# A change to a kernel

A Trainium2 kernel in raw Bass. Each change is traced through the code before it is run; then its result is given, and at the end why.

## The inputs

The reference program's inputs, by name, type and shape:

~~~text
x: float32 [8192, 64]
adj: float32 [8192, 8192]
L0_gnn_u: float32 [8192, 64]
L1_gnn_W: float32 [128, 64]
L1_gnn_b: float32 [64]
L2_gnn_W: float32 [64, 64]
L3_gnn_W: float32 [64, 128]
~~~

## The kernel

This version passes the check below. Parts that the changes do not touch are left out, as marked.

~~~python
from contextlib import ExitStack
import concourse.bass as bass
from concourse import mybir
N = 8192
F = 64
P = 128
TILES = N // P
ROWS = 16
LAST = ROWS - 1
TPR = TILES // ROWS
COLS = TPR * P
FEATS = TPR * F
UNIT = TPR * COLS
RING = 12
QUARTERS = 4
HEAD = 4
QUARTER = 32
LAYERS = 4
P_DROP = 0.1
LN_EPS = 1e-5
L2_EPS = 1e-12
LEAST_DEGREE = 2.0 ** -100
SINGLES = [list(range(LAST, b, -1)) for b in range(ROWS)]
PE_SUMS = [SINGLES[b][1:7 - b] for b in range(6)] + [[]] * (ROWS - 6)
DVE_SUMS = [[g for g in SINGLES[b] + list(range(b)) if g not in PE_SUMS[b]] for b in range(ROWS)]
FIRST_A = (((3, 1), (1, 1)), ((3, 2), (2, 1)), ((3, 3), (2, 2)))
FIRST_C = (((0, 0), (1, 0)), ((3, 0), (2, 0)))
SECOND_D = (((1, 0), (0, 0)), ((2, 0), (3, 0)), ((1, 1), (3, 1)), ((2, 1), (3, 2)), ((2, 2), (3, 3)))
def upper(job):
    return LAST - 1 - job[0], LAST - job[1]
def lower(job):
    return job
HEAD_PLACE = {2: upper, 3: lower}
GROUPS_AFTER = {b: [] for b in range(HEAD, ROWS)}
# ... lines 35 to 40 left out
FINAL_ROWS = [0, 1, 14, 13, 12] + list(range(2, 12))
GROUPS = [qr for b in range(HEAD, ROWS) for qr in GROUPS_AFTER[b]] + [(3, r) for r in FINAL_ROWS]
def group_sources(quad, r):
    return [g for g in range(4 * quad, 4 * quad + 4) if g > r]
ORDER = (list(range(ROWS)), list(range(LAST, -1, -1)), list(range(ROWS)),
         [0, 1, 15, 14, 13, 12] + list(range(2, 12)))
def rank(layer, b):
    return layer * ROWS + ORDER[layer].index(b)
PARTS = ([(1, b) for b in range(LAST)] + [(2, b) for b in range(LAST - 1, -1, -1)] +
         [(3, b) for b in range(LAST)])
TURNS_LATE = {4: [0], 5: [1, 2], 6: [3, 4]} | {b: [b - 2] for b in range(7, ROWS)}
TURNS = ([(1, b) for b in (14, 13, 12, 11, 15, 10, 9, 8, 7, 6, 5, 4, 3, 2, 1, 0)] +
        [(3, b) for b in range(ROWS)])
BANK_UP = {13: 0, 12: 2, 11: 4, 14: 3, 10: 1}
for b in range(9, -1, -1):
    BANK_UP[b] = BANK_UP[b + 5]
BANK_DOWN = {3: 0, 1: 3, 2: 2, 0: 4} | {b: (1, 0, 2)[(b - HEAD) % 3] for b in range(HEAD, ROWS)}
LATE_GROUP = sum(len(GROUPS_AFTER[b]) for b in range(HEAD, LAST))
LATE_BANKS = (BANK_DOWN[LAST - 2], BANK_DOWN[LAST - 1], 3, 4)
def group_bank(n):
    return 3 + n % 2 if n < LATE_GROUP else LATE_BANKS[(n - LATE_GROUP) % 4]
def group_waited_for(n):
    return max((m for m in range(n) if group_bank(m) == group_bank(n)), default=None)
# ... lines 64 to 76 left out
LOADS = loads_in_order()
RING_LOADS = [key for key in LOADS if key[0] != "diag"]
PLACE = {key: n for n, key in enumerate(RING_LOADS)}
DIAGS = {key: n for n, key in enumerate(key for key in LOADS if key[0] == "diag")}
def units_let_go():
    out = list(RING_LOADS)
    for phase in (2, 3):
        at = PLACE[(phase, *HEAD_PLACE[phase](FIRST_A[0][0]))]
        ended = [(phase, *HEAD_PLACE[phase](job)) for step in SECOND_D for job in step]
        out[at:at + len(ended)] = ended
    return out
FREED = {key: n for n, key in enumerate(units_let_go())}
SUMMED = {key: n for n, key in enumerate((1, b, g) for b in range(ROWS) for g in DVE_SUMS[b])}
PROLOGUE = (3, 2, 1, 0)
ADDED = [1, 3, 2, 0] + list(range(HEAD, ROWS))
USED = [b for b in ADDED if b > 0]
def gnn_stack(nc, x_in, u_in, stream_in, w1_in, b1_in, w2_in, w3_in, x_out):
    fp32 = mybir.dt.float32
    ALU = mybir.AluOpType
    ACT = mybir.ActivationFunctionType
    X = mybir.AxisListType.X
    ctx = ExitStack()
    with ctx:
        def sbuf(name, shape):
            return ctx.enter_context(nc.sbuf_tensor(name, shape, fp32))
        def psum(name, shape):
            return ctx.enter_context(nc.psum_tensor(name, shape, fp32))
        def sem(name):
            return ctx.enter_context(nc.semaphore(name))
# ... lines 106 to 112 left out
        row_sum = sbuf("row_sum", [P, UNIT])
        row_total = [sbuf(f"row_total{i}", [P, 2 * COLS]) for i in range(2)]
        z_sb = sbuf("z_sb", [P, FEATS])
        centred = sbuf("centred", [P, FEATS])
        squares = sbuf("squares", [P, FEATS])
        scaled = [sbuf(f"scaled{i}", [P, FEATS]) for i in range(2)]
        ident = sbuf("ident", [P, P])
# ... lines 120 to 122 left out
        below = sbuf("below", [P, LAYERS, F])
        bias = sbuf("bias", [P, F])
# ... lines 125 to 134 left out
        deg_rsqrt = sbuf("deg_rsqrt", [P, TILES])
        acc = [psum(f"acc{i}", [P, COLS]) for i in range(5)]
        Z = psum("Z", [P, FEATS])
        HT = psum("HT", [P, 2 * P])
        DEG = psum("DEG", [P, COLS])
        xu_loaded = [sem(f"xu_loaded{q}") for q in range(QUARTERS)]
        weights_loaded = sem("weights_loaded")
# ... lines 142 to 155 left out
        group_folded = sem("group_folded")
        last_copied = sem("last_copied")
        last_zeroed = sem("last_zeroed")
        z_done = sem("z_done")
        z_taken = sem("z_taken")
        total_ready = sem("total_ready")
        totals_counted = sem("totals_counted")
# ... lines 163 to 165 left out
        hT_done = sem("hT_done")
# ... lines 167 to 175 left out
        def own(buf, b):
            return buf[:, b * FEATS:(b + 1) * FEATS]
        def own_y(b, half=None):
            rows = slice(0, P) if half is None else slice(half * F, (half + 1) * F)
            return y[rows, b * COLS:(b + 1) * COLS]
        def half_of(bank, half):
            return acc[bank][half * F:(half + 1) * F, :]
        def by_tile(ap):
            return ap.rearrange("p (t f) -> p t f", f=F)
        def of_row(buf, b):
            return buf[:, b * TPR:(b + 1) * TPR]
        def source_tile(buf, k):
            return buf[:, k * COLS:(k + 1) * COLS]
        def slot(key):
            return ring[PLACE[key] % RING]
        def loaded(key):
            return unit_loaded[PLACE[key] % RING], 16 * (PLACE[key] // RING + 1)
        def diag_slot(phase, b):
            return diag[DIAGS["diag", phase, b] % 2]
        def diag_arrived(phase, b):
            n = DIAGS["diag", phase, b]
            return diag_loaded[n % 2], 16 * (n // 2 + 1)
        def freed(key):
            return unit_freed, FREED[key] + 1
        def diag_let_go(phase, b):
            return diag_freed, DIAGS["diag", phase, b] + 1
        def state(layer, b):
            return h_ready, 1 + PROLOGUE.index(b // TPR) if layer == 0 else QUARTERS + rank(layer - 1, b) + 1
        def crossing(unit):
            return (unit[:, 0:3 * (COLS + P)].rearrange("p (k c) -> p k c", k=3)[:, :, 0:P],
                    unit[:, 3 * (COLS + P):UNIT])
        def kept(b):
            at = ADDED.index(b) % 4 * COLS
            return (row_sum[:, at:at + 3 * P].rearrange("p (k c) -> p k c", k=3), row_sum[:, at + 3 * P:at + COLS])
        def diag_unit(b):
            return slot((3, b, b)) if b < HEAD else diag_slot(3, b)
        def diag_unit_arrived(b):
            return loaded((3, b, b)) if b < HEAD else diag_arrived(3, b)
        def plus_one(b):
            return diag_plus_one, ROWS + ADDED.index(b) + 1
        def restored(b):
            return diag_restored, ADDED.index(b) + 1
        def gathered(layer, b):
            place = ORDER[layer].index(b) + 1
            return (sums_ready, place) if layer == 1 else (y_copied, place + layer // 2 * ROWS)
        @block.sync
        def _(sp):
            quarter = TILES * F // QUARTERS
            for q in PROLOGUE:
                part = slice(q * quarter, (q + 1) * quarter)
                sp.dma_start(x[:, part], x_in[:, part]).then_inc(xu_loaded[q], 16)
                sp.dma_start(u[:, part], u_in[:, part]).then_inc(xu_loaded[q], 16)
            for key in LOADS:
                if key[0] == "diag":
                    n = DIAGS[key]
                    if n >= 2:
                        sp.wait_ge(diag_freed, n - 1)
                    sp.dma_start(diag[n % 2][:, :], stream_in[key[2], key[2]]).then_inc(diag_loaded[n % 2], 16)
                else:
                    n = PLACE[key]
                    if n >= RING:
                        before = RING_LOADS[n - RING]
                        sp.wait_ge(*freed(before))
                        if before in SUMMED:
                            sp.wait_ge(unit_summed, SUMMED[before] + 1)
                    sp.dma_start(ring[n % RING][:, :],
                                 stream_in[key[1], key[2]]).then_inc(unit_loaded[n % RING], 16)
        @block.gpsimd
        def _(gp):
            nc.gpsimd.memset(own_y(LAST, 1), 0.0).then_inc(gp_step, 1)
            gp.wait_ge(gp_step, 1)
            nc.gpsimd.memset(ident[:, :], 0.0)
            nc.gpsimd.memset(picker[:, :], 0.0)
            nc.gpsimd.memset(chosen[:, :], 0.0)
            nc.gpsimd.memset(below[:, 0, :], 0.0).then_inc(gp_step, 1)
            gp.wait_ge(gp_step, 2)
            nc.gpsimd.memset(picker[:, F - 1:F], 1.0)
            nc.gpsimd.affine_select(out=ident[:, :], in_=ident[:, :], compare_op=ALU.not_equal, fill=1.0,
                                    base=0, pattern=[[-1, P]], channel_multiplier=1)
            nc.gpsimd.affine_select(out=below[:, 0, :], in_=below[:, 0, :], compare_op=ALU.not_equal,
                                    fill=1.0, base=0, pattern=[[-1, F]],
                                    channel_multiplier=1).then_inc(gp_step, 1)
            gp.wait_ge(gp_step, 3)
            for quarter in range(4):
                nc.gpsimd.affine_select(out=chosen[:, :], in_=chosen[:, :], compare_op=ALU.not_equal, fill=1.0,
                                        base=-QUARTER * quarter, pattern=[[-1, ROWS]],
                                        channel_multiplier=1).then_inc(gp_step, 1)
                gp.wait_ge(gp_step, 4 + quarter)
            nc.gpsimd.affine_select(out=below[:, 0, :], in_=below[:, 0, :], compare_op=ALU.not_equal,
                                    fill=1.0, base=-F, pattern=[[-1, F]],
                                    channel_multiplier=1).then_inc(consts_ready, 1)
            gp.wait_ge(z_done, rank(1, LAST) + 1)
            nc.gpsimd.memset(own_y(LAST, 1), 0.0).then_inc(last_zeroed, 1)
        @block.scalar
        def _(act):
            act.dma_start(below[0:F, 1, :], w1_in[F:2 * F, :]).then_inc(weights_loaded, 16)
            act.dma_start(below[F:2 * F, 1, :], w1_in[0:F, :]).then_inc(weights_loaded, 16)
            act.dma_start(below[0:F, 2, :], w2_in).then_inc(weights_loaded, 16)
            act.dma_start(below[F:2 * F, 2, :], w2_in).then_inc(weights_loaded, 16)
            act.dma_start(below[0:F, 3, :], w3_in[F:2 * F, :]).then_inc(weights_loaded, 16)
            act.dma_start(below[F:2 * F, 3, :], w3_in[0:F, :]).then_inc(weights_loaded, 16)
            act.dma_start(bias[:, :], b1_in.to_broadcast([P, F])).then_inc(weights_loaded, 16)
            roots = 0
            def root(out, in_):
                nonlocal roots
                roots += 1
                act.wait_ge(root_asked, roots)
                nc.scalar.activation(out, in_, ACT.Sqrt).then_inc(root_done, 1)
            def norm_root():
                root(rooted[:, 0:TPR], to_root[:, 0:TPR])
            def degree_root():
                root(deg_rooted[:, :], deg_to_root[:, :])
            def copy_y(b, bank, half):
                nc.scalar.copy(own_y(b, 0), half_of(bank, half)).then_inc(y_copied, 1)
            def copy_y_both(b, low, high):
                nc.scalar.copy(own_y(b, 0), half_of(low, 0))
                nc.scalar.copy(own_y(b, 1), half_of(high, 1)).then_inc(y_copied, 1)
            def copy_part(layer, b, bank, half):
                nc.scalar.copy(own_y(b, 1 if layer == 2 else 0), half_of(bank, half)).then_inc(part_copied, 1)
            def copy_hT(layer, b):
                act.wait_ge(hT_done, TURNS.index((layer, b)) + 1)
                by_parity = own_y(b, 1).rearrange("p (k l n) -> p l k n", k=2, l=2)
                for parity in range(2):
                    turned = HT[parity * F:(parity + 1) * F, :].rearrange("p (k n) -> p k n", k=2)
                    done = nc.scalar.copy(by_parity[:, parity], turned)
                done.then_inc(hT_copied, 1)
            def keep_diag(b):
                act.wait_ge(*diag_unit_arrived(b))
                n = ADDED.index(b)
                if n == 0:
                    act.wait_ge(total_ready, ROWS)
                if n >= 4:
                    act.wait_ge(*restored(ADDED[n - 4]))
                (three, last), (to_three, to_last) = crossing(diag_unit(b)), kept(b)
                nc.scalar.copy(to_three, three)
                nc.scalar.copy(to_last, last).then_inc(diag_kept, 1)
            def restore_diag(b):
                if b == 0:
                    act.wait_ge(head_done, 4 + 1)
                else:
                    act.wait_ge(diag_used, ROWS + USED.index(b) + 1)
                (three, last), (to_three, to_last) = kept(b), crossing(diag_unit(b))
                nc.scalar.copy(to_three, three)
                nc.scalar.copy(to_last, last).then_inc(diag_restored, 1)
            for _ in PROLOGUE:
                root(rooted[:, :], to_root[:, :])
            for b in range(ROWS):
                if b > 0:
                    norm_root()
                if b == LAST:
                    act.wait_ge(totals_counted, ROWS // 2)
                    nc.scalar.copy(degree_rows[:, :], DEG[:, :]).then_inc(deg_copied, 1)
                    degree_root()
                    copy_hT(1, 14)
                    copy_hT(1, 13)
                if b > 0:
                    act.wait_ge(*diag_let_go(1, b - 1))
                    act.wait_ge(z_done, rank(0, b - 1) + 1)
                    copy_part(1, b - 1, (b - 1) % 2, 1)
                if b == LAST:
# ... lines 336 to 346 left out
            act.wait_ge(*diag_let_go(1, LAST))
            nc.scalar.copy(own_y(LAST, 0), half_of(1, 0)).then_inc(last_copied, 1)
            copy_hT(1, LAST)
            for _ in range(4):
# ... lines 351 to 364 left out
            norm_root()
            for b in range(LAST - 1 - HEAD, -1, -1):
                if b < LAST - 1 - HEAD:
                    act.wait_ge(z_done, rank(1, b + 1) + 1)
                    copy_part(2, b + 1, BANK_UP[b + 1], 0)
                    norm_root()
                    norm_root()
                copy_hT(1, b)
                if b == 0:
                    for r in ADDED[:HEAD]:
                        keep_diag(r)
            act.wait_ge(z_done, rank(1, 0) + 1)
            copy_part(2, 0, BANK_UP[0], 0)
            norm_root()
# ... lines 379 to 400 left out
            for b in range(HEAD, ROWS):
# ... lines 402 to 404 left out
                if b > HEAD:
                    act.wait_ge(*diag_let_go(3, b - 1))
                    copy_part(3, b - 1, BANK_DOWN[b - 1], 1)
                act.wait_ge(diag_used, ROWS + USED.index(b) + 1)
                copy_y(b, BANK_DOWN[b], 0)
                restore_diag(b)
                norm_root()
            copy_hT(3, 14)
            copy_hT(3, 15)
            act.wait_ge(*diag_let_go(3, LAST))
            nc.scalar.copy(own_y(LAST, 0), half_of(BANK_DOWN[LAST], 0)).then_inc(last_copied, 1)
            for b in ORDER[3]:
                act.wait_ge(h_ready, QUARTERS + rank(3, b) + 1)
                act.dma_start(x_out[:, b * FEATS:(b + 1) * FEATS], own(x, b)).then_inc(out_stored, 16)
            act.wait_ge(out_stored, 16 * ROWS)
        @block.tensor
        def _(pe):
            def mm(bank, half, layer, J, moving, start, stop):
                return nc.tensor.matmul(half_of(bank, half), h[layer % 2][:, J], moving, start=start, stop=stop)
            def await_unit(key, *layers):
                pe.wait_ge(*loaded(key))
                for layer in layers:
                    pe.wait_ge(*state(layer, key[2]))
            def alone(key, layer, low, high, first, last_low, last_high):
                for k in (0, 2):
                    J = key[2] * TPR + k
                    mm(low, 0, layer, J, source_tile(slot(key), k), first and k == 0, last_low and k == 2)
                    done = mm(high, 1, layer, J + 1, source_tile(slot(key), k + 1),
                              first and k == 0, last_high and k == 2)
                done.then_inc(unit_freed, 1)
            def both(key, layer, bank, first, first_next, last, last_next):
                for k in range(TPR):
                    J = key[2] * TPR + k
                    mm(bank, 0, layer, J, source_tile(slot(key), k), first and k == 0, last and k == TPR - 1)
                    done = mm(bank, 1, layer + 1, J, source_tile(slot(key), k),
                              first_next and k == 0, last_next and k == TPR - 1)
                done.then_inc(unit_freed, 1)
            def both_at_once(key, bank, first, last):
                for k in range(TPR):
                    J = key[2] * TPR + k
                    done = nc.tensor.matmul(acc[bank][:, :], states[:, J * 2 * F:(J + 1) * 2 * F],
                                            source_tile(slot(key), k), start=first and k == 0,
                                            stop=last and k == TPR - 1)
                done.then_inc(unit_freed, 1)
            def finish(layer, b):
                n = rank(layer, b)
                if layer < 3:
                    pe.wait_ge(*gathered(layer, b))
                elif b == LAST:
                    pe.wait_ge(sums_ready, ROWS + 1)
                else:
                    pe.wait_ge(group_folded, GROUPS.index((3, b)) + 1)
                if layer % 2:
                    pe.wait_ge(hT_copied, TURNS.index((layer, b)) + 1)
                if layer == 2 and b == LAST:
                    pe.wait_ge(last_zeroed, 1)
                if n >= 1:
                    pe.wait_ge(z_taken, n)
                for t in range(TPR):
                    mm_z = nc.tensor.matmul(Z[:, t * F:(t + 1) * F], own_y(b)[:, t * P:(t + 1) * P], below[:, layer, :],
                                            start=True, stop=True)
                mm_z.then_inc(z_done, 1)
            def pick(b):
                return picker[:, F - 1 - b:F - 1 - b + QUARTER]
            def count_unit(key):
                for k in range(TPR):
                    nc.tensor.matmul(DEG[k * QUARTER:(k + 1) * QUARTER, :], pick(key[1]), source_tile(slot(key), k),
                                     start=key == (1, 0, PE_SUMS[0][0]), stop=False)
            def count_totals(b):
                pe.wait_ge(total_ready, b + 1)
                for half in range(2):
                    for r in (b - 1, b):
                        quarter = r % 2 * 2 + half
                        mm_d = nc.tensor.matmul(DEG[quarter * QUARTER:(quarter + 1) * QUARTER, :], pick(r),
                                                row_total[r % 2][:, half * COLS:(half + 1) * COLS],
                                                start=False, stop=b == LAST)
                mm_d.then_inc(totals_counted, 1)
            def turn_degrees():
                pe.wait_ge(deg_copied, 1)
                for t in range(TPR):
                    mm_d = nc.tensor.matmul(HT[:, t * ROWS:(t + 1) * ROWS], degree_rows[:, t * P:(t + 1) * P],
                                            chosen[:, :], start=True, stop=True)
                mm_d.then_inc(deg_turned, 1)
            def turn_own(layer, b):
                n = TURNS.index((layer, b))
                pe.wait_ge(scaled_ready, n + 1)
                if n >= 1:
                    pe.wait_ge(hT_copied, n)
                else:
                    pe.wait_ge(deg_taken, 1)
                for k in range(2):
                    columns = slice(k * P, (k + 1) * P)
                    mm_t = nc.tensor.transpose(HT[:, columns], scaled[n % 2][:, columns], ident[:, :])
                mm_t.then_inc(hT_done, 1)
            def head_first(phase, step, behind=None):
                banks = BANK_UP if phase == 2 else BANK_DOWN
                for k in range(TPR):
                    for half, job in enumerate(step):
                        b, g = HEAD_PLACE[phase](job)
                        key = (phase, b, g)
                        if k == 0:
                            await_unit(key, phase - 1)
                            if b == g:
                                pe.wait_ge(*plus_one(b))
                        done = mm(banks[b], half, phase - 1, g * TPR + k, source_tile(slot(key), k),
                                  k == 0 and job[1] == min(job[0], 1), k == TPR - 1 and job[1] == 0)
                        if k == TPR - 1 and job[1] == 0:
                            done.then_inc(head_done, 1)
                        elif k == TPR - 1 and b == g:
                            done.then_inc(diag_used, 1)
                    if k == 1 and behind is not None:
                        behind()
            def head_second(phase, step, behind=None):
                banks = BANK_UP if phase == 2 else BANK_DOWN
                for k in range(TPR):
                    for half, job in enumerate(step):
                        b, g = HEAD_PLACE[phase](job)
                        key = (phase, b, g)
                        if k == 0:
                            await_unit(key, phase)
                            if b == g:
                                pe.wait_ge(*restored(b))
                        done = mm(banks[b], half, phase, g * TPR + k, source_tile(slot(key), k),
                                  k == 0 and job[1] == 0, k == TPR - 1 and job[1] == job[0])
                        if k == TPR - 1:
                            done.then_inc(unit_freed, 1)
                    if k == 1 and behind is not None:
                        behind()
            def await_group_bank(n):
                before = group_waited_for(n)
                if before is not None:
                    pe.wait_ge(group_folded, before + 1)
                elif n < LATE_GROUP:
                    pe.wait_ge(part_copied, PARTS.index((3, 1)) + 1)
                else:
                    r = LAST - 2 + LATE_BANKS.index(group_bank(n))
                    pe.wait_ge(*gathered(2, r))
                    pe.wait_ge(part_copied, PARTS.index((3, r)) + 1)
            pe.wait_ge(consts_ready, 1)
            for b in range(ROWS):
# ... lines 545 to 547 left out
                for i, g in enumerate(SINGLES[b]):
# ... lines 549 to 552 left out
                    if i == min(1, LAST - 1 - b) and b > 0 and b % 2 == 0:
                        count_totals(b - 1)
                    if i == 0 and b > 0:
                        finish(0, b - 1)
                if b >= 2:
                    pe.wait_ge(part_copied, PARTS.index((1, b - 2)) + 1)
                for g in range(b - 1):
                    await_unit((1, b, g), 0, 1)
                    both((1, b, g), 0, low, b == LAST and g == 0, g == 0, False, False)
                    if b == LAST and g == 0:
                        finish(0, b - 1)
                    if b == LAST and g == 10:
                        count_totals(LAST)
                    if b == LAST and g == 11:
# ... lines 567 to 570 left out
                if b == 0:
                    for k in (0, 2):
                        mm(low, 0, 0, k, source_tile(diag_slot(1, b), k), False, k == 2)
                        done = mm(high, 1, 0, k + 1, source_tile(diag_slot(1, b), k + 1), False, k == 2)
                    done.then_inc(diag_used, 1)
                else:
                    pe.wait_ge(diag_plus_one, b)
# ... lines 578 to 582 left out
                    used.then_inc(diag_used, 1)
                    done.then_inc(diag_freed, 1)
                    if b == LAST:
                        turn_own(1, 12)
                    await_unit((1, b, b - 1), 0, 1)
                    both((1, b, b - 1), 0, low, False, b == 1, True, False)
            turn_own(1, 11)
            pe.wait_ge(weights_loaded, 7 * 16)
            pe.wait_ge(part_copied, PARTS.index((1, 14)) + 1)
            head_first(2, FIRST_A[0], behind=lambda: finish(0, LAST))
            head_first(2, FIRST_A[1])
# ... lines 594 to 596 left out
            for k in (0, 1):
                J = LAST * TPR + k
                mm(1, 1, 1, J, source_tile(diag_slot(1, LAST), k), False, k == 1)
                done = mm(1, 0, 1, J + 2, source_tile(diag_slot(1, LAST), k + 2), k == 0, k == 1)
            done.then_inc(diag_freed, 1)
            turn_own(1, LAST)
            head_first(2, FIRST_C[0], behind=lambda: finish(1, LAST))
# ... lines 604 to 609 left out
            for b in range(LAST - 1 - HEAD, -1, -1):
                pe.wait_ge(*gathered(1, b + 5))
                if b + 5 < LAST:
                    pe.wait_ge(part_copied, PARTS.index((2, b + 5)) + 1)
                sources = list(range(LAST, b, -1))
                for i, g in enumerate(sources):
                    await_unit((2, b, g), 1, 2)
                    both_at_once((2, b, g), BANK_UP[b], g == LAST, g == b + 1)
                    if i == 0 and b < LAST - 1 - HEAD:
                        finish(1, b + 1)
                    if i == 2:
                        turn_own(1, b)
            pe.wait_ge(part_copied, PARTS.index((2, 1)) + 1)
            head_first(3, FIRST_A[0], behind=lambda: finish(1, 0))
            head_first(3, FIRST_A[1])
# ... lines 625 to 631 left out
            head_second(3, SECOND_D[3])
            head_second(3, SECOND_D[4])
            unfinished = []
            for b in range(HEAD, ROWS):
                bank = BANK_DOWN[b]
                if b == HEAD:
                    pe.wait_ge(*gathered(1, 0))
                    pe.wait_ge(part_copied, PARTS.index((2, 0)) + 1)
                else:
                    held = {5: 3, 6: 2}.get(b, b - 3)
                    pe.wait_ge(*gathered(2, held))
                    pe.wait_ge(part_copied, PARTS.index((3, held)) + 1)
                turns = TURNS_LATE[b]
                for i, g in enumerate(range(b - 1)):
                    await_unit((3, b, g), 2, 3)
                    both_at_once((3, b, g), bank, i == 0, False)
                    if unfinished:
                        finish(2, unfinished.pop())
                    if i < len(turns):
                        turn_own(3, turns[i])
                await_unit((3, b, b - 1), 2, 3)
                both_at_once((3, b, b - 1), bank, False, False)
                pe.wait_ge(*diag_arrived(3, b))
# ... lines 655 to 663 left out
                if b > HEAD:
                    done.then_inc(diag_freed, 1)
                unfinished.append(b)
                for quad, r in GROUPS_AFTER[b]:
# ... lines 668 to 670 left out
                    for g in sources:
                        await_unit((4, r, g), 3)
                        alone((4, r, g), 3, group_bank(n), group_bank(n), g == sources[0],
                              g == sources[-1], g == sources[-1])
                        if unfinished:
                            finish(2, unfinished.pop())
            ended = []
            for place, r in enumerate(FINAL_ROWS):
                if place == 2:
                    pe.wait_ge(*gathered(2, LAST))
                    pe.wait_ge(*restored(LAST))
                    bank = BANK_DOWN[LAST]
                    for k in (0, 1):
                        J = LAST * TPR + k
                        mm(bank, 1, 3, J, source_tile(diag_slot(3, LAST), k), False, k == 1)
                        done = mm(bank, 0, 3, J + 2, source_tile(diag_slot(3, LAST), k + 2), k == 0, k == 1)
                    done.then_inc(diag_freed, 1)
                    finish(3, ended.pop())
                    ended.append(LAST)
# ... lines 690 to 692 left out
                for i, g in enumerate(sources):
# ... lines 694 to 696 left out
                    if place < 2:
                        if i == 1:
                            turn_own(3, 14 + place)
                    if ended:
                        finish(3, ended.pop())
                ended.append(r)
            finish(3, ended.pop())
        @block.vector
        def _(dve):
            steps = 0
            roots = 0
            def chain(instruction):
                nonlocal steps
                steps += 1
                instruction.then_inc(dve_step, 1)
                dve.wait_ge(dve_step, steps)
            def spread(ap):
                return ap.unsqueeze(2).to_broadcast([P, ap.shape[1], F])
            def ask_root(out, in_, scale, offset):
                nonlocal roots
                roots += 1
                nc.vector.tensor_scalar(out, in_, scale, offset, ALU.mult, ALU.add).then_inc(root_asked, 1)
            def ask_root_of(out, in_, least):
                nonlocal roots
                roots += 1
                nc.vector.tensor_scalar(out, in_, least, None, ALU.max).then_inc(root_asked, 1)
            def layer_norm(xs, cen, sq, n, meanwhile=None):
                m, v = mean[:, 0:n], inverse[:, 0:n]
                chain(nc.vector.tensor_reduce(m, by_tile(xs), X, ALU.add))
                chain(nc.vector.scalar_tensor_tensor(out=by_tile(cen), in0=spread(m), scalar=-1.0 / F,
                                                     in1=by_tile(xs), op0=ALU.mult, op1=ALU.add))
                chain(nc.vector.tensor_tensor(sq, cen, cen, ALU.mult))
                chain(nc.vector.tensor_reduce(v, by_tile(sq), X, ALU.add))
                ask_root(to_root[:, 0:n], v, 1.0 / F, LN_EPS)
                if meanwhile is not None:
                    meanwhile()
                dve.wait_ge(root_done, roots)
                chain(nc.vector.reciprocal(v, rooted[:, 0:n]))
            def prologue(q):
# ... lines 736 to 738 left out
                n = TILES // QUARTERS
                dve.wait_ge(xu_loaded[q], 32)
                layer_norm(x[:, part], cen, sq, n)
                chain(nc.vector.tensor_scalar(inverse[:, 0:n], inverse[:, 0:n], 1.0 / (1.0 - P_DROP), None, ALU.mult))
# ... lines 743 to 747 left out
            def take_z(layer, b):
                dve.wait_ge(z_done, rank(layer, b) + 1)
                return Z[:, :]
            def z_read(layer, b, instruction):
                n = rank(layer, b)
                instruction.then_inc(z_taken, 1)
                dve.wait_ge(z_taken, n + 1)
            def scaled_z(layer, b, scales):
                z = take_z(layer, b)
                z_read(layer, b, nc.vector.tensor_tensor(by_tile(z_sb[:, :]), by_tile(z), spread(of_row(scales, b)),
                                                         ALU.mult))
            def next_states(layer, b, scale=None, meanwhile=None):
                xs, v = own(x, b), inverse[:, 0:TPR]
                layer_norm(xs, centred[:, :], squares[:, :], TPR, meanwhile)
                if scale is not None:
                    chain(nc.vector.tensor_tensor(v, v, scale, ALU.mult))
                nc.vector.scalar_tensor_tensor(out=h[(layer + 1) % 2][:, b * TPR:(b + 1) * TPR],
                                               in0=by_tile(centred[:, :]),
                                               scalar=0.0, in1=spread(v), op0=ALU.max,
                                               op1=ALU.mult).then_inc(h_ready, 1)
                dve.wait_ge(*state(layer + 1, b))
            def end_layer_0(b):
                z = take_z(0, b)
                z_read(0, b, nc.vector.tensor_tensor(own(x, b), z, own(x, b), ALU.add))
                next_states(0, b)
            def gather_1(b):
# ... lines 774 to 777 left out
                elif b > LAST - 1 - HEAD:
                    dve.wait_ge(head_done, {14: 1, 13: 2, 12: 4, 11: 3}[b])
                    dve.wait_ge(part_copied, PARTS.index((1, b)) + 1)
                    fresh, put_by = half_of(BANK_UP[b], {14: 0, 13: 1, 12: 1, 11: 0}[b]), own_y(b, 0)
                else:
# ... lines 783 to 802 left out
            def end_layer_2(b):
                scaled_z(2, b, deg_rsqrt)
                chain(nc.vector.tensor_tensor(own(x, b), z_sb[:, :], own(x, b), ALU.add))
                next_states(2, b)
            def end_layer_3(b):
                scaled_z(3, b, deg_inverse)
                nc.vector.tensor_tensor(own(x, b), z_sb[:, :], own(x, b), ALU.add).then_inc(h_ready, 1)
                dve.wait_ge(h_ready, QUARTERS + rank(3, b) + 1)
            def sum_unit(key, count):
                dve.wait_ge(*loaded(key))
                before = row_sum[:, :] if count > 1 else slot(count_first)[:, :]
                nc.vector.tensor_tensor(row_sum[:, :], before, slot(key)[:, :],
                                        ALU.add).then_inc(unit_summed, 1 if count > 1 else 2)
                dve.wait_ge(unit_summed, SUMMED[key] + 1)
            def sum_diag(b):
                dve.wait_ge(*diag_arrived(1, b))
                chain(nc.vector.tensor_tensor(row_sum[:, :], row_sum[:, :], diag_slot(1, b)[:, :], ALU.add))
            def fold(b):
                if b >= 2:
                    dve.wait_ge(totals_counted, b // 2)
                nc.vector.tensor_tensor(row_total[b % 2][:, :], row_sum[:, 0:2 * COLS], row_sum[:, 2 * COLS:4 * COLS],
                                        ALU.add).then_inc(total_ready, 1)
                dve.wait_ge(total_ready, b + 1)
            def add_one(b):
                three, last = crossing(diag_slot(1, b))
                dve.wait_ge(diag_used, b + 1)
                chain(nc.vector.tensor_tensor(three, three, ident[:, :].unsqueeze(1).to_broadcast([P, 3, P]), ALU.add))
                nc.vector.tensor_tensor(last, last, ident[:, :], ALU.add).then_inc(diag_plus_one, 1)
            def add_one_again(b):
                three, last = crossing(diag_unit(b))
                dve.wait_ge(*diag_unit_arrived(b))
                dve.wait_ge(diag_kept, ADDED.index(b) + 1)
                chain(nc.vector.tensor_tensor(three, three, ident[:, :].unsqueeze(1).to_broadcast([P, 3, P]), ALU.add))
                nc.vector.tensor_tensor(last, last, ident[:, :], ALU.add).then_inc(diag_plus_one, 1)
            def degrees():
                dve.wait_ge(deg_turned, 1)
                nc.vector.tensor_scalar(degree[:, :].rearrange("p (b t) -> p t b", t=TPR),
                                        HT[:, 0:TILES].rearrange("p (t b) -> p t b", t=TPR),
                                        1.0, None, ALU.add).then_inc(deg_taken, 1)
                dve.wait_ge(deg_taken, 1)
                chain(nc.vector.tensor_scalar(deg_clipped[:, :], degree[:, :], 1.0, None, ALU.max))
                ask_root_of(deg_to_root[:, :], degree[:, :], LEAST_DEGREE)
            def degree_factors():
                chain(nc.vector.reciprocal(deg_clipped_inverse[:, :], deg_clipped[:, :]))
                chain(nc.vector.reciprocal(deg_inverse[:, :], degree[:, :]))
                dve.wait_ge(root_done, roots)
                chain(nc.vector.reciprocal(deg_rsqrt[:, :], deg_rooted[:, :]))
                chain(nc.vector.scalar_tensor_tensor(out=deg_rsqrt[:, :], in0=degree[:, :], scalar=0.0,
                                                     in1=deg_rsqrt[:, :], op0=ALU.is_gt, op1=ALU.mult))
            def scale_own(layer, b):
                n = TURNS.index((layer, b))
                if n >= 2:
                    dve.wait_ge(hT_done, n - 1)
                nc.vector.tensor_tensor(by_tile(scaled[n % 2][:, :]), h[layer % 2][:, b * TPR:(b + 1) * TPR],
                                        spread(of_row(deg_clipped if layer == 1 else degree, b)),
                                        ALU.mult).then_inc(scaled_ready, 1)
            def fold_group(quad, r):
                n = GROUPS.index((quad, r))
                dve.wait_ge(*freed((4, r, group_sources(quad, r)[-1])))
                dve.wait_ge(part_copied, PARTS.index((3, r)) + 1)
                bank = group_bank(n)
                chain(nc.vector.tensor_tensor(own_y(r, 0), half_of(bank, 0), own_y(r, 0), ALU.add))
                nc.vector.tensor_tensor(own_y(r, 0), half_of(bank, 1), own_y(r, 0), ALU.add).then_inc(group_folded, 1)
                dve.wait_ge(group_folded, n + 1)
            def gather_last():
                dve.wait_ge(*diag_let_go(3, LAST))
                bank = BANK_DOWN[LAST]
                dve.wait_ge(last_copied, 2)
                nc.vector.tensor_tensor(own_y(LAST, 0), half_of(bank, 1), own_y(LAST, 0),
                                        ALU.add).then_inc(sums_ready, 1)
# ... lines 873 to 930 left out
def kernel(x, adj, L0_gnn_u, L1_gnn_W, L1_gnn_b, L2_gnn_W, L3_gnn_W):
# ... lines 932 to 946 left out
    args = [nc.dram_tensor(name, v.shape, mybir.dt.from_np(v.dtype), kind="ExternalInput").ap()
            for name, v in arrays.items()]
    out = nc.dram_tensor("x_out", (P, TILES * F), mybir.dt.float32, kind="ExternalOutput").ap()
# ... lines 950 to 953 left out
~~~

## The check

Each version is built for the chip and then run in the instruction-level simulator with its race detector on. The run must end, and the outputs must be finite and agree with the reference within bounds. A version can fail by a data race, a semaphore race, a deadlock, NaN or inf, wrong values, a read of memory that it has not written, or a refusal by the build. The simulator fills memory that was never written with NaN and refuses most reads of bytes that still belong to an earlier tile.

## Change 1, to the kernel above

~~~diff
--- before.py
+++ after.py
@@ -21,7 +21,7 @@
 L2_EPS = 1e-12
 LEAST_DEGREE = 2.0 ** -100
 SINGLES = [list(range(LAST, b, -1)) for b in range(ROWS)]
-PE_SUMS = [SINGLES[b][1:7 - b] for b in range(6)] + [[]] * (ROWS - 6)
+PE_SUMS = [SINGLES[0][:8]] + [SINGLES[b][1:7 - b] for b in range(1, 6)] + [[]] * (ROWS - 6)
 DVE_SUMS = [[g for g in SINGLES[b] + list(range(b)) if g not in PE_SUMS[b]] for b in range(ROWS)]
 FIRST_A = (((3, 1), (1, 1)), ((3, 2), (2, 1)), ((3, 3), (2, 2)))
 FIRST_C = (((0, 0), (1, 0)), ((3, 0), (2, 0)))
@@ -87,7 +87,10 @@
     return out
 FREED = {key: n for n, key in enumerate(units_let_go())}
 SUMMED = {key: n for n, key in enumerate((1, b, g) for b in range(ROWS) for g in DVE_SUMS[b])}
+PRODUCTS = ([(0, b) for b in range(LAST)] + [(1, b) for b in range(LAST - 1 - HEAD, 0, -1)] +
+            [(2, b) for b in range(HEAD, ROWS)] + [(3, 0)] + [(3, b) for b in range(2, 11)])
 PROLOGUE = (3, 2, 1, 0)
+WEIGHTS_ROW = 11
 ADDED = [1, 3, 2, 0] + list(range(HEAD, ROWS))
 USED = [b for b in ADDED if b > 0]
 def gnn_stack(nc, x_in, u_in, stream_in, w1_in, b1_in, w2_in, w3_in, x_out):
@@ -113,6 +116,7 @@
         row_sum = sbuf("row_sum", [P, UNIT])
         row_total = [sbuf(f"row_total{i}", [P, 2 * COLS]) for i in range(2)]
         z_sb = sbuf("z_sb", [P, FEATS])
+        product = sbuf("product", [P, 2 * P])
         centred = sbuf("centred", [P, FEATS])
         squares = sbuf("squares", [P, FEATS])
         scaled = [sbuf(f"scaled{i}", [P, FEATS]) for i in range(2)]
@@ -156,6 +160,8 @@
         group_folded = sem("group_folded")
         last_copied = sem("last_copied")
         last_zeroed = sem("last_zeroed")
+        product_done = sem("product_done")
+        product_copied = sem("product_copied")
         z_done = sem("z_done")
         z_taken = sem("z_taken")
         total_ready = sem("total_ready")
@@ -180,6 +186,8 @@
             return y[rows, b * COLS:(b + 1) * COLS]
         def half_of(bank, half):
             return acc[bank][half * F:(half + 1) * F, :]
+        def product_bank(layer):
+            return HT if layer == 0 else DEG
         def by_tile(ap):
             return ap.rearrange("p (t f) -> p t f", f=F)
         def of_row(buf, b):
@@ -221,11 +229,12 @@
         @block.sync
         def _(sp):
             quarter = TILES * F // QUARTERS
-            for q in PROLOGUE:
-                part = slice(q * quarter, (q + 1) * quarter)
-                sp.dma_start(x[:, part], x_in[:, part]).then_inc(xu_loaded[q], 16)
-                sp.dma_start(u[:, part], u_in[:, part]).then_inc(xu_loaded[q], 16)
-            for key in LOADS:
+            for place, key in enumerate(LOADS):
+                if place < QUARTERS:
+                    q = PROLOGUE[place]
+                    part = slice(q * quarter, (q + 1) * quarter)
+                    sp.dma_start(x[:, part], x_in[:, part]).then_inc(xu_loaded[q], 16)
+                    sp.dma_start(u[:, part], u_in[:, part]).then_inc(xu_loaded[q], 16)
                 if key[0] == "diag":
                     n = DIAGS[key]
                     if n >= 2:
@@ -268,13 +277,6 @@
             nc.gpsimd.memset(own_y(LAST, 1), 0.0).then_inc(last_zeroed, 1)
         @block.scalar
         def _(act):
-            act.dma_start(below[0:F, 1, :], w1_in[F:2 * F, :]).then_inc(weights_loaded, 16)
-            act.dma_start(below[F:2 * F, 1, :], w1_in[0:F, :]).then_inc(weights_loaded, 16)
-            act.dma_start(below[0:F, 2, :], w2_in).then_inc(weights_loaded, 16)
-            act.dma_start(below[F:2 * F, 2, :], w2_in).then_inc(weights_loaded, 16)
-            act.dma_start(below[0:F, 3, :], w3_in[F:2 * F, :]).then_inc(weights_loaded, 16)
-            act.dma_start(below[F:2 * F, 3, :], w3_in[0:F, :]).then_inc(weights_loaded, 16)
-            act.dma_start(bias[:, :], b1_in.to_broadcast([P, F])).then_inc(weights_loaded, 16)
             roots = 0
             def root(out, in_):
                 nonlocal roots
@@ -292,6 +294,9 @@
                 nc.scalar.copy(own_y(b, 1), half_of(high, 1)).then_inc(y_copied, 1)
             def copy_part(layer, b, bank, half):
                 nc.scalar.copy(own_y(b, 1 if layer == 2 else 0), half_of(bank, half)).then_inc(part_copied, 1)
+            def copy_product(layer, b):
+                act.wait_ge(product_done, PRODUCTS.index((layer, b)) + 1)
+                nc.scalar.copy(product[:, :], product_bank(layer)[:, 0:2 * P]).then_inc(product_copied, 1)
             def copy_hT(layer, b):
                 act.wait_ge(hT_done, TURNS.index((layer, b)) + 1)
                 by_parity = own_y(b, 1).rearrange("p (k l n) -> p l k n", k=2, l=2)
@@ -317,10 +322,21 @@
                 (three, last), (to_three, to_last) = kept(b), crossing(diag_unit(b))
                 nc.scalar.copy(to_three, three)
                 nc.scalar.copy(to_last, last).then_inc(diag_restored, 1)
+            def load_weights():
+                act.dma_start(below[0:F, 1, :], w1_in[F:2 * F, :]).then_inc(weights_loaded, 16)
+                act.dma_start(below[F:2 * F, 1, :], w1_in[0:F, :]).then_inc(weights_loaded, 16)
+                act.dma_start(below[0:F, 2, :], w2_in).then_inc(weights_loaded, 16)
+                act.dma_start(below[F:2 * F, 2, :], w2_in).then_inc(weights_loaded, 16)
+                act.dma_start(below[0:F, 3, :], w3_in[F:2 * F, :]).then_inc(weights_loaded, 16)
+                act.dma_start(below[F:2 * F, 3, :], w3_in[0:F, :]).then_inc(weights_loaded, 16)
+                act.dma_start(bias[:, :], b1_in.to_broadcast([P, F])).then_inc(weights_loaded, 16)
             for _ in PROLOGUE:
                 root(rooted[:, :], to_root[:, :])
             for b in range(ROWS):
+                if b == WEIGHTS_ROW:
+                    load_weights()
                 if b > 0:
+                    copy_product(0, b - 1)
                     norm_root()
                 if b == LAST:
                     act.wait_ge(totals_counted, ROWS // 2)
@@ -365,6 +381,7 @@
             norm_root()
             for b in range(LAST - 1 - HEAD, -1, -1):
                 if b < LAST - 1 - HEAD:
+                    copy_product(1, b + 1)
                     act.wait_ge(z_done, rank(1, b + 1) + 1)
                     copy_part(2, b + 1, BANK_UP[b + 1], 0)
                     norm_root()
@@ -408,12 +425,16 @@
                 act.wait_ge(diag_used, ROWS + USED.index(b) + 1)
                 copy_y(b, BANK_DOWN[b], 0)
                 restore_diag(b)
+                copy_product(2, b)
                 norm_root()
             copy_hT(3, 14)
+            copy_product(3, 0)
             copy_hT(3, 15)
             act.wait_ge(*diag_let_go(3, LAST))
             nc.scalar.copy(own_y(LAST, 0), half_of(BANK_DOWN[LAST], 0)).then_inc(last_copied, 1)
             for b in ORDER[3]:
+                if b > 0 and (3, b) in PRODUCTS:
+                    copy_product(3, b)
                 act.wait_ge(h_ready, QUARTERS + rank(3, b) + 1)
                 act.dma_start(x_out[:, b * FEATS:(b + 1) * FEATS], own(x, b)).then_inc(out_stored, 16)
             act.wait_ge(out_stored, 16 * ROWS)
@@ -446,8 +467,7 @@
                                             source_tile(slot(key), k), start=first and k == 0,
                                             stop=last and k == TPR - 1)
                 done.then_inc(unit_freed, 1)
-            def finish(layer, b):
-                n = rank(layer, b)
+            def await_sums(layer, b):
                 if layer < 3:
                     pe.wait_ge(*gathered(layer, b))
                 elif b == LAST:
@@ -458,11 +478,32 @@
                     pe.wait_ge(hT_copied, TURNS.index((layer, b)) + 1)
                 if layer == 2 and b == LAST:
                     pe.wait_ge(last_zeroed, 1)
-                if n >= 1:
-                    pe.wait_ge(z_taken, n)
+            def finish(layer, b):
+                n = rank(layer, b)
+                await_sums(layer, b)
+                pe.wait_ge(z_taken, n)
                 for t in range(TPR):
                     mm_z = nc.tensor.matmul(Z[:, t * F:(t + 1) * F], own_y(b)[:, t * P:(t + 1) * P], below[:, layer, :],
                                             start=True, stop=True)
+                mm_z.then_inc(z_done, 1)
+            def multiply(layer, b):
+                n = PRODUCTS.index((layer, b))
+                await_sums(layer, b)
+                if n >= 1:
+                    pe.wait_ge(product_copied, n)
+                sums = own_y(b).rearrange("p (k l n) -> p l k n", k=2, l=2)
+                for half in range(2):
+                    out = product_bank(layer)[half * F:(half + 1) * F, 0:2 * P].rearrange("p (k n) -> p k n", k=2)
+                    mm_p = nc.tensor.matmul(out, below[:, layer, :], sums[:, half], start=True, stop=True)
+                mm_p.then_inc(product_done, 1)
+            def turn_product(layer, b):
+                pe.wait_ge(product_copied, PRODUCTS.index((layer, b)) + 1)
+                n = rank(layer, b)
+                if n >= 1:
+                    pe.wait_ge(z_taken, n)
+                for k in range(2):
+                    columns = slice(k * P, (k + 1) * P)
+                    mm_z = nc.tensor.transpose(Z[:, columns], product[:, columns], ident[:, :])
                 mm_z.then_inc(z_done, 1)
             def pick(b):
                 return picker[:, F - 1 - b:F - 1 - b + QUARTER]
@@ -553,14 +594,18 @@
                     if i == min(1, LAST - 1 - b) and b > 0 and b % 2 == 0:
                         count_totals(b - 1)
                     if i == 0 and b > 0:
-                        finish(0, b - 1)
+                        multiply(0, b - 1)
+                    if i == 1 and b > 0:
+                        turn_product(0, b - 1)
                 if b >= 2:
                     pe.wait_ge(part_copied, PARTS.index((1, b - 2)) + 1)
                 for g in range(b - 1):
                     await_unit((1, b, g), 0, 1)
                     both((1, b, g), 0, low, b == LAST and g == 0, g == 0, False, False)
                     if b == LAST and g == 0:
-                        finish(0, b - 1)
+                        multiply(0, b - 1)
+                    if (b, g) in ((LAST - 1, 0), (LAST, 1)):
+                        turn_product(0, b - 1)
                     if b == LAST and g == 10:
                         count_totals(LAST)
                     if b == LAST and g == 11:
@@ -616,8 +661,10 @@
                     await_unit((2, b, g), 1, 2)
                     both_at_once((2, b, g), BANK_UP[b], g == LAST, g == b + 1)
                     if i == 0 and b < LAST - 1 - HEAD:
-                        finish(1, b + 1)
-                    if i == 2:
+                        multiply(1, b + 1)
+                    if i == 1 and b < LAST - 1 - HEAD:
+                        turn_product(1, b + 1)
+                    if i == (2 if b == LAST - 1 - HEAD else 4):
                         turn_own(1, b)
             pe.wait_ge(part_copied, PARTS.index((2, 1)) + 1)
             head_first(3, FIRST_A[0], behind=lambda: finish(1, 0))
@@ -632,6 +679,13 @@
             head_second(3, SECOND_D[3])
             head_second(3, SECOND_D[4])
             unfinished = []
+            unturned = []
+            def go_on(layer):
+                if unturned:
+                    turn_product(layer, unturned.pop())
+                elif unfinished:
+                    unturned.append(unfinished.pop())
+                    multiply(layer, unturned[0])
             for b in range(HEAD, ROWS):
                 bank = BANK_DOWN[b]
                 if b == HEAD:
@@ -645,10 +699,9 @@
                 for i, g in enumerate(range(b - 1)):
                     await_unit((3, b, g), 2, 3)
                     both_at_once((3, b, g), bank, i == 0, False)
-                    if unfinished:
-                        finish(2, unfinished.pop())
-                    if i < len(turns):
-                        turn_own(3, turns[i])
+                    go_on(2)
+                    if i in (0, 3) and i // 3 < len(turns):
+                        turn_own(3, turns[i // 3])
                 await_unit((3, b, b - 1), 2, 3)
                 both_at_once((3, b, b - 1), bank, False, False)
                 pe.wait_ge(*diag_arrived(3, b))
@@ -672,9 +725,9 @@
                         await_unit((4, r, g), 3)
                         alone((4, r, g), 3, group_bank(n), group_bank(n), g == sources[0],
                               g == sources[-1], g == sources[-1])
-                        if unfinished:
-                            finish(2, unfinished.pop())
+                        go_on(2)
             ended = []
+            multiplied = []
             for place, r in enumerate(FINAL_ROWS):
                 if place == 2:
                     pe.wait_ge(*gathered(2, LAST))
@@ -697,7 +750,12 @@
                     if place < 2:
                         if i == 1:
                             turn_own(3, 14 + place)
-                    if ended:
+                    if multiplied:
+                        turn_product(3, multiplied.pop())
+                    if ended and (3, ended[0]) in PRODUCTS:
+                        multiplied.append(ended.pop())
+                        multiply(3, multiplied[0])
+                    elif ended:
                         finish(3, ended.pop())
                 ended.append(r)
             finish(3, ended.pop())
~~~

### Trace

**1. The hunks.**
- `PE_SUMS[0]` becomes `SINGLES[0][:8]` = 15..8 (was 14..9). It touches `DVE_SUMS`, `SUMMED` and the DEG `start` flag.
- New list `PRODUCTS` (15+10+12+1+9 = 47 entries) and `WEIGHTS_ROW = 11`.
- New SBUF `product` [128, 256] fp32, 1 KiB per partition.
- New semaphores `product_done` and `product_copied`.
- `product_bank`: HT for layer 0, DEG otherwise.
- SP: the x/u loads are interleaved with the first four `LOADS`.
- ACT: the weight DMAs move into `load_weights()` at b = 11.
- ACT: `copy_product` is new, called in four places.
- PE: `finish` is split into `await_sums` and `finish`, with `z_taken` now waited unconditionally. `multiply` and `turn_product` are new.
- PE loops: they replace `finish` in phases 1, 2, 3 (`go_on`) and the final rows, and the `turn_own` positions move.

**2. Layout.** `sums[:, half]` is node tiles half and half+2, so `out[half*64+f, k, n]` is z of tile 2k+half. Transposing block k gives Z column k·128+half·64+f = t·64+f, the layout `finish` wrote. The output is 64 partitions × 256 fp32 (1 KiB, inside one bank), starting at partition 0 or 64. The copy is PSUM→SBUF on ACT, and the transpose is SBUF→PSUM in fp32. All operands are legal.

**3. PE_SUMS.** The `start` key is now (1,0,15), the first unit counted, so each DEG quadrant is still started by its first matmul. `DVE_SUMS[0]` = 7..1. The call of `count_unit` (549–552) and the DVE schedule (873–930) are left out.

**4. Moved loads.** The first four keys have n < 12 or diag n < 2, so no SP wait precedes an x/u load. The weights are first read at layer 1, after `pe.wait_ge(weights_loaded, 7 * 16)`, and ACT reaches b = 11 without needing that PE point. Layer 0 reads `below[:, 0, :]`, covered by `consts_ready`. The reader of `bias` is in `end_layer_1`, left out; it follows a layer-1 `z_done`, which is issued after that PE wait.

**5. finish.** The remaining calls are (0,15), (1,15..11), (1,0), (2,0..3) and (3,1/15/14/13/12/11). All have n ≥ 1, so the unconditional wait has the same value as before.

**6. Phase 1 order.**
- PE row b does `multiply(0,b-1)` at i=0 and the turn at i=1.
- b=14 has `SINGLES`=[15], so its turn comes at g=0. b=15 multiplies at g=0 and turns at g=1.
- ACT does `copy_product(0,b-1)`, then `norm_root`, then `copy_part(1,b-1)` waiting on `z_done`.
- `multiply(0,b-1)` needs `y_copied` ≥ b from lines 336–346, left out. `finish` had the same need, and `norm_root` already depended on it at that place, so no new cycle arises.

**7. HT shared with turn_degrees: can product (0,14) be overwritten?** `turn_degrees` waits `deg_copied`, raised by the ACT copy issued after `copy_product(0,14)`. PE also passed `product_copied` ≥ 15 in `turn_product(0,14)` at g=1, before g=10 and g=11. `degrees()` reads HT after the last layer-0 product. The suspicion closes on that g=1 wait.

**8. DEG reuse.** The first write is `multiply(1,10)`, long after the PE wait on `deg_copied`. No accumulation group stays open in DEG by then.

**9. `product` overwrite (WAR).**
- Copy n+1 waits `product_done` ≥ n+2, raised by multiply n+1's last matmul.
- The Trainium skill (TensorE) states that matmuls complete in program order, so this covers turn n when turn n is issued before multiply n+1.
- Phases 1 and 2 alternate multiply and turn. `go_on` turns before it multiplies, and the final loop pops `multiplied` first.
- PSUM WAR is closed by `pe.wait_ge(product_copied, n)`.

**10. Phase 2.**
- b=10: `turn_own(1,10)` at i=2, as before.
- b=9: multiply(1,10) at i=0, turn at i=1, `turn_own(1,9)` at i=4; there are 6 sources.
- ACT for b=9: `copy_product(1,10)`, `copy_part`, two roots, `copy_hT(1,9)`. `multiply(1,10)` needs `hT_copied` for row 10, done in ACT's b=10 trip.
- b=0: multiply(1,1) has index 24.
- PE order and ACT order agree.

**11. Phase 3: can `go_on` starve a state wait?**
- `unfinished.append(b)` is followed by `go_on` calls in the groups (`GROUPS_AFTER`, lines 35–40, left out) or in row b+1.
- Row 5 has 4 trips: multiply(2,4) by i=0 and the turn by i=1. `await_unit((3,5,4),2,3)` needs state(3,4), which comes after the turn.
- If a group has a single source, the turn slips to the next unit. Groups need state(3,g) for sources g > r, which could include row b itself. In the old code `finish` came after the first unit, in the new code the turn comes after the second. A group whose second source is row b would therefore hang. Whether such a group exists depends on the unseen lines.
- Row 15: `unfinished`=[15] must get two `go_on` calls from `GROUPS_AFTER[15]`. The old code needed one; the group sizes are left out.

**12. ACT order against the moved turns.**
- ACT trip b ends with `restore_diag(b)`, `copy_product(2,b)`, `norm_root`. Lines 402–404, left out, hold the start of trip b+1.
- PE row 5: multiply(2,4) is issued by i=0, then `turn_own(3,1)`. The turn is issued by i=1; it needs ACT's `copy_product(2,4)` and has it available. i=3 does `turn_own(3,2)`, which waits `hT_copied` for row 1.
- That copy stands behind `norm_root` for (2,4), which needs the turn, already issued.
- Row 4 has i=0..2 and turns=[0]; rows 5 and 6 have i=3. All turns are issued.
- `turn_own` also waits `scaled_ready`. From row 5 on, at i=0 it now precedes `z_done`(2,b-1) unless the groups already multiplied or turned it. If DVE issues `scale_own(3,b-2)` after `end_layer_2(b-1)`, PE hangs. The old PE order allowed either DVE order, and the diff leaves DVE unchanged. The DVE order is left out.

**13. Final rows.**
- place 0 (r=0): `turn_own(3,14)`, matched by ACT `copy_hT(3,14)`.
- place 1: multiply(3,0) at i=0, then `turn_own(3,15)` and `turn_product(3,0)` at i=1. ACT does `copy_product(3,0)` then `copy_hT(3,15)`, which is consistent.
- place 2: finish(3,1). Row 14 has source [15], giving finish(3,15); then 14, 13 and 12 follow.
- Rows 2..11 have four sources (12..15): multiply at i=0 and turn at i=1 of the next row. Row 11 goes through the last `finish`.
- ACT skips b=0 and copies (3,2)..(3,10) before each `h_ready` wait. The `z_done` order matches `ORDER[3]`.
- In `multiply(3,0)`, `product_copied` ≥ 37 is met by `copy_product(2,15)`.

**14. Release of y.** The GpSimd memset waits `z_done` for rank(1,15), which still goes through `finish`. In phases 1 and 2 the `copy_part` of a multiplied row waits `z_done`, which follows the multiply's read of `own_y`. `last_zeroed` is kept in `await_sums`.

**15. Weighing.** The printed lines show no certain fault. The possible faults:
- a hang from the one-unit-later `z_done` against the unseen DVE or group order (steps 11, 12);
- a race on `product` if engine order were not counted (step 9).

The riskiest new printed access is ACT's overwrite of `product`. It is closed by `act.wait_ge(product_done, ...)`, raised by a matmul issued after the transposes that read it. The forecast is a pass.

Verdict before the run: it passes the check (chance of passing: 64 in 100).

### Result

The version passed the check.

## Why change 1 passed

A near version failed with a data race:

~~~text
PsumBankConflict: PSUM bank conflict (core 0): Activation READ(turned) and the earlier PE WRITE(turned) both use PSUM bank 6, partitions 0-31, and nothing orders them: the earlier instruction is PE instruction #2644 and engine Activation is only synchronized with PE instructions through #2642.
Prior Instruction I-6306 :  PE Matmult out=[dt.float32@turned_set+128:[[512, 128], [1, 128]]] in=[dt.float32@ident_set:[[128, 128], [1, 128]], dt.float32@scaled0_set+128:[[256, 128], [1, 128]]] start_tensor_calc=True stop_tensor_calc=True is_transpose=True tile_size=(128, 128) tile_position=(0, 0)  update:S[hT_done]++1
[cut]
~~~

From that version to this one:

~~~diff
--- before.py
+++ after.py
@@ -140,7 +140,5 @@
         acc = [psum(f"acc{i}", [P, COLS]) for i in range(5)]
         Z = psum("Z", [P, FEATS])
-        turned = psum("turned", [P, 4 * P])
-        HT = turned[:, 0:2 * P]
-        PRODUCT = turned[:, 2 * P:4 * P]
+        HT = psum("HT", [P, 2 * P])
         DEG = psum("DEG", [P, COLS])
         xu_loaded = [sem(f"xu_loaded{q}") for q in range(QUARTERS)]
@@ -189,4 +187,6 @@
         def half_of(bank, half):
             return acc[bank][half * F:(half + 1) * F, :]
+        def product_bank(layer):
+            return HT if layer == 0 else DEG
         def by_tile(ap):
             return ap.rearrange("p (t f) -> p t f", f=F)
@@ -297,11 +297,11 @@
             def copy_product(layer, b):
                 act.wait_ge(product_done, PRODUCTS.index((layer, b)) + 1)
-                nc.scalar.copy(product[:, :], PRODUCT).then_inc(product_copied, 1)
+                nc.scalar.copy(product[:, :], product_bank(layer)[:, 0:2 * P]).then_inc(product_copied, 1)
             def copy_hT(layer, b):
                 act.wait_ge(hT_done, TURNS.index((layer, b)) + 1)
                 by_parity = own_y(b, 1).rearrange("p (k l n) -> p l k n", k=2, l=2)
                 for parity in range(2):
-                    half_turned = HT[parity * F:(parity + 1) * F, :].rearrange("p (k n) -> p k n", k=2)
-                    done = nc.scalar.copy(by_parity[:, parity], half_turned)
+                    turned = HT[parity * F:(parity + 1) * F, :].rearrange("p (k n) -> p k n", k=2)
+                    done = nc.scalar.copy(by_parity[:, parity], turned)
                 done.then_inc(hT_copied, 1)
             def keep_diag(b):
@@ -494,5 +494,5 @@
                 sums = own_y(b).rearrange("p (k l n) -> p l k n", k=2, l=2)
                 for half in range(2):
-                    out = PRODUCT[half * F:(half + 1) * F, :].rearrange("p (k n) -> p k n", k=2)
+                    out = product_bank(layer)[half * F:(half + 1) * F, 0:2 * P].rearrange("p (k n) -> p k n", k=2)
                     mm_p = nc.tensor.matmul(out, below[:, layer, :], sums[:, half], start=True, stop=True)
                 mm_p.then_inc(product_done, 1)
~~~

The easiest place to break was the PSUM home of the new product. `product_bank` returns `HT if layer == 0 else DEG`, so from layer 1 on ACT's `copy_product` reads DEG while `turn_own` transposes into HT, a separate tensor.

The near version put `HT` and `PRODUCT` in the two halves of `turned`: 512 fp32 per partition, one 2 KiB bank. Its message names a PE transpose of `scaled0` into `turned_set+128`, raising `hT_done` (the k=1 transpose of `turn_own`), against an ACT read of `turned` in bank 6. Of the printed ACT reads of `turned`, only `copy_product` fits: it waits only on `product_done`, and a `turn_own` issued after `multiply` is not covered. Multiply(2,7) then `turn_own(3,6)` has this shape, and that turn has index 22 and reads `scaled0`, as the message says. `copy_hT` waits on `hT_done`, and the next turn waits on `hT_copied`, so those two are ordered.

The rule is in the Trainium skill, PSUM — Partial Sum Buffer: two engines on one bank × quadrant collide even at disjoint columns. The message agrees.

Layer 0 may use HT because its last copy, (0,14), stands on ACT before the copy raising `deg_copied`, which `turn_degrees` awaits; PE also passes `product_copied` ≥ 15 in `turn_product(0,14)` before the printed `turn_own` calls. DEG is idle once `deg_copied` is passed, and `pe.wait_ge(product_copied, n)` guards each refill. Neither version was run on a chip here.

The trace in hindsight. The forecast was right, but the trace ranked the overwrite of `product` as riskiest and never tested `copy_product` against `turn_own` by bank. Steps 7 and 8 cover the lifetimes of HT and DEG, which is half of that reason; step 9 closes the refills.

Step 1 is false in "called in four places": the diff adds five calls of `copy_product`. Step 5's list of remaining `finish` calls agrees with `PRODUCTS`, but the printed ones are only (0,15), (1,15), (1,0) and layer 3; the others are inferred for left-out lines. Steps 3, 4, 6, 11 and 12 also rested on left-out lines. The pass settles the hangs left open in steps 11 and 12 for the simulator.

To carry over. When a change adds a PSUM buffer that ScalarE evacuates, find its bank and list every PE write to that bank, other columns included, that can be issued after the matmul the copy waits on. Reusing another tensor's bank is safe where a wait shows that tensor's users have finished.
